# A change to a kernel

A Trainium2 kernel in raw Bass. Each change is traced through the code before it is run; then its result is given, and at the end why.

## The inputs

From the reference program:

~~~python
kernel_name = 'mk_xattn_ffn_d1_seqx_r2_2a8f8b'
~~~

The reference program's inputs, by name, type and shape:

~~~text
x: float32 [32, 256, 512]
ctx_1024: float32 [32, 256, 512]
mask_SxS2_bk0: bool [256, 256]
L0_xattn_wq: float32 [512, 512]
L0_xattn_bq: float32 [512]
L0_xattn_wk: float32 [512, 512]
L0_xattn_bk: float32 [512]
L0_xattn_wv: float32 [512, 512]
L0_xattn_bv: float32 [512]
L0_xattn_wo: float32 [512, 512]
L0_xattn_bo: float32 [512]
L0_ffn_w_gate: float32 [512, 8]
L0_ffn_c_fc: float32 [8, 512, 1536]
L0_ffn_c_proj: float32 [8, 768, 512]
~~~

## The kernel

This version passes the check below. Parts that the changes do not touch are left out, as marked.

~~~python
import concourse.bass as bass
from concourse import mybir
F32 = mybir.dt.float32
F32R = mybir.dt.float32r
I32 = mybir.dt.int32
U32 = mybir.dt.uint32
U8 = mybir.dt.uint8
ALU = mybir.AluOpType
ACT = mybir.ActivationFunctionType
X_AXIS = mybir.AxisListType.X
P = 128
BATCH, SEQ, D = 32, 256, 512
HEADS, DK = 16, 32
TILES = SEQ // P
DC = D // P
HPC = P // DK
TOKENS = BATCH * SEQ
EXPERTS, TOP_K, CAPACITY = 8, 2, 2048
DFF = 3 * D
GATE = DFF // 2
MC = GATE // P
SLOTS = CAPACITY // P
# ... lines 23 to 28 stand in the diff
SCALE = float(DK) ** -0.5
LAG = 3
PASSES = ((0, 0), (0, 1), (1, 0))
HALVES = 2
STACKED = 16 * len(PASSES) * HPC
W_ORDER = (1, 0, 2, 3)
def need(eng, sem, value):
    if isinstance(value, int) and value <= 0:
        return
    eng.wait_ge(sem, value)
def is_step(n, number):
    return isinstance(n, int) and n == number
def settle(eng):
    eng.nop(nofuse=True)
def attention_block(nc, x, ctx_t, mask, w_attn, b_qk, b_v, b_o, w_gate, out, xn2_rows, table):
# ... lines 44 to 47 left out
    with ExitStack() as stack:
        def sb(name, shape, dt=F32):
            return stack.enter_context(nc.sbuf_tensor(name, shape, dt))
        def ps(name, shape):
            return stack.enter_context(nc.psum_tensor(name, shape, F32))
        def sem(name):
            return stack.enter_context(nc.semaphore(name))
        w_hi = sb("w_hi", [P, 4, DC, D], F32R)
        w_lo = sb("w_lo", [P, 4, DC, D], F32R)
        w_parts = (w_hi, w_lo)
        wg = sb("wg", [P, DC, EXPERTS])
        bias_qk = sb("bias_qk", [P, 2, DC])
        bias_v = sb("bias_v", [P, D])
        bias_o = sb("bias_o", [P, D])
        mask_u8 = sb("mask_u8", [P, TILES, SEQ], U8)
        mask_add = sb("mask_add", [P, TILES, SEQ])
        row_any = sb("row_any", [P, TILES])
        ident = sb("ident", [P, P])
        before = sb("before", [P, P])
# ... lines 67 to 72 left out
        xin = sb("xin", [P, 2, TILES, D])
        xn = sb("xn", [P, TILES, D])
        xt = [sb("xt_hi", [P, DC, SEQ], F32R), sb("xt_lo", [P, DC, SEQ], F32R)]
        x_bo = sb("x_bo", [P, TILES, D])
        zeros = x_bo[:, 0, :]
        cin = sb("cin", [P, DC, SEQ])
        ct = [sb("ct_hi", [P, 2, DC, SEQ], F32R), sb("ct_lo", [P, 2, DC, SEQ], F32R)]
# ... lines 80 to 86 left out
        low = sb("low", [P, 4, TILES])
# ... lines 88 to 93 left out
        w_raw = [a.rearrange("p a t (c i) -> p (a t c) i", i=i).rearrange("p (c j) i -> p c (j i)", j=D // i)
# ... lines 95 to 114 left out
        place_i = sb("place_i", [P, TILES, TOP_K], I32)
        rec = sb("rec", [P, TILES, TOP_K, 2], I32)
# ... lines 117 to 121 left out
        setup_loaded = sem("setup_loaded")
        w_loaded = [sem(f"w_loaded{i}") for i in range(4)]
        w_hi_done = sem("w_hi_done")
        w_split = sem("w_split")
        pool_const = sem("pool_const")
        dve_const = sem("dve_const")
# ... lines 128 to 133 left out
        ln1_rstd = sem("ln1_rstd")
        xn_ready = sem("xn_ready")
        xt_full = sem("xt_full")
        xt_hi_done = sem("xt_hi_done")
        xt_split = sem("xt_split")
        ct_hi_done = sem("ct_hi_done")
        ct_split = sem("ct_split")
        xbo_ready = sem("xbo_ready")
# ... lines 142 to 147 left out
        stacked = [[sem(f"{name}_stacked{half}") for half in range(HALVES)] for name in "qk"]
# ... lines 149 to 179 left out
        rec_ready = sem("rec_ready")
        rec_stored = sem("rec_stored")
        def steps(eng, step):
            for n in range(-2, LOOPED):
                step(n, n % 2)
            with eng.Fori(LOOPED // 2, (BATCH - 3) // 2) as j:
                step(j * 2 + 1, 1, inner=True)
                step(j * 2 + 2, 0, inner=True)
            for n in range(BATCH - 3, BATCH + 1):
# ... lines 189 to 194 stand in the diff
        def has(n, inner, ahead):
            return inner or 0 <= n + ahead < BATCH
        def load_c(eng, n):
            need(eng, ct_split, n * DC)
            settle(eng)
# ... lines 200 to 216 stand in the diff
                    chunks = slice(half * DC // HALVES, (half + 1) * DC // HALVES)
                    need(sp, scored, (n - 1) * HEADS + (half + 1) * HEADS // HALVES)
                    settle(sp)
                    sp.wait_ge((q_ready, k_ready)[which], n * DC + (half + 1) * DC // HALVES)
                    for r in range(HPC):
                        for i, parts in enumerate(PASSES):
                            source = qk[parts[which]][r * DK:(r + 1) * DK, which, chunks, :]
                            sp.dma_start(stacks[which][i * DK:(i + 1) * DK, chunks, r, :].bitcast(F32),
                                         source.bitcast(F32)).then_inc(stacked[which][half], 16)
# ... lines 226 to 233 stand in the diff
                        for e in range(EXPERTS):
                            sp.dma_start(table[e * CAPACITY:(e + 1) * CAPACITY, :].rearrange(
                                "(p s) r -> p s r", p=P), default_rec[:, :, :]).then_inc(defaults_stored, 16)
                        sp.dma_start(out[TOKENS:TOKENS + P, :], zeros).then_inc(defaults_stored, 16)
                        sp.dma_start(xn2_rows[TOKENS:TOKENS + P, :], zeros).then_inc(defaults_stored, 16)
                        return
                    if has(n, inner, 0):
# ... lines 241 to 246 left out
                sp.wait_ge(defaults_stored, 16 * (EXPERTS + 2))
                sp.wait_ge(x2_stored, 16 * BATCH)
                sp.wait_ge(xn2_stored, 16 * BATCH)
            @block.gpsimd
            def _(pool):
                nc.gpsimd.memset(ident[:, :], 0.0).then_inc(pool_const, 1)
                nc.gpsimd.memset(before[:, :], 0.0).then_inc(pool_const, 1)
                nc.gpsimd.memset(zeros, 0.0).then_inc(pool_const, 1)
                nc.gpsimd.iota(default_rec[:, :, 0], pattern=[[0, SLOTS]], base=TOKENS,
                               channel_multiplier=1).then_inc(pool_const, 1)
                nc.gpsimd.iota(default_rec[:, :, 1], pattern=[[0, SLOTS]], base=0,
                               channel_multiplier=0).then_inc(pool_const, 1)
                nc.gpsimd.memset(half_pow[:, :], -0.5).then_inc(pool_const, 1)
                pool.wait_ge(pool_const, 6)
                nc.gpsimd.affine_select(out=ident[:, :], in_=ident[:, :], compare_op=ALU.not_equal, fill=1.0,
                                        base=0, pattern=[[-1, P]], channel_multiplier=1).then_inc(pool_const, 1)
                nc.gpsimd.affine_select(out=before[:, :], in_=before[:, :], compare_op=ALU.is_ge, fill=1.0,
                                        base=0, pattern=[[-1, P]], channel_multiplier=1).then_inc(pool_const, 1)
                nc.gpsimd.iota(expert_ids[:, :], pattern=[[1, EXPERTS]], base=0, channel_multiplier=0,
                               allow_small_or_imprecise_dtypes=True).then_inc(pool_const, 1)
                nc.gpsimd.iota(list_base[:, :, :], pattern=[[0, TILES], [CAPACITY, EXPERTS]], base=0,
# ... lines 268 to 273 stand in the diff
                    nc.gpsimd.tensor_scalar(shifted[:, which, :], moments[:, which, :, 1], LN_EPS, 0.0,
                                            ALU.add, ALU.add).then_inc(shift_done, 1)
                    pool.wait_ge(shift_done, count)
                    nc.gpsimd.tensor_tensor(rstd[:, which, :], shifted[:, which, :], half_pow[:, :],
                                            ALU.pow).then_inc(rstd_done, 1)
                def step(n, p, inner=False):
                    q = 1 - p
                    for s in range(HEADS):
                        g = n * HEADS + s
                        if (s == 0 and has(n, inner, -1)) or (s > 0 and has(n, inner, 0)):
                            r = (s - 1) % 4
                            pool.wait_ge(inverted, g)
                            settle(pool)
                            for t in range(TILES):
# ... lines 288 to 334 stand in the diff
                def step(n, p, inner=False):
                    q = 1 - p
# ... lines 337 to 347 stand in the diff
                            need(act, wo_full, n * TILES)
                        nc.scalar.copy(at[0][:, slot, :], attn_ps[slot % 2][:, 0:SEQ]).then_inc(at_hi_done, 1)
                    for s in range(HEADS):
                        g = n * HEADS + s
                        if tail if s < LAG else heads:
# ... lines 353 to 355 left out
                            nc.scalar.copy(probs_t[:, r], probs_t_ps[r][:, :, :]).then_inc(turned_copied, 1)
# ... lines 357 to 359 left out
                        if heads:
                            act.wait_ge(masked, g + 1)
                            need(act, turned, g - 3)
                            for t in range(TILES):
                                last = nc.scalar.activation(probs[:, s % 4, t, :], neg_scores[:, s % 2, t, :],
                                                            ACT.Exp, scale=-1.0, bias=low[:, s % 4, t:t + 1],
                                                            accum_out=row_sum[:, s % 4, t:t + 1])
                            last.then_inc(exped, 1)
                        if s in (0, 3) and proj:
                            t = s // 3
                            if t == 0:
                                need(act, q_full, (n + 1) * 2)
# ... lines 372 to 378 stand in the diff
                            settle(act)
                            act.dma_start(out_rows[n - 1], x2).then_inc(x2_stored, 16)
                        if s == 8 and tail:
# ... lines 382 to 388 stand in the diff
                            act.wait_ge((q_full, k_full)[which], (n + 1) * 2 + half + 1)
                            need(act, stacked[which][half], (n + 1) * STACKED)
                            if is_step(n, -1):
                                act.wait_ge(dve_const, 4)
                                act.wait_ge(setup_loaded, 80)
                            for i in range(2):
                                m = half * 2 + i
# ... lines 396 to 401 stand in the diff
                            attn_hi(n * DC + (s - LAG) // HPC - 1, (s - LAG) // HPC - 1)
                        if s in (9, 11) and tail:
# ... lines 404 to 406 left out
                            nc.scalar.copy(x2t[:, :, t * P:(t + 1) * P], bank_of(X, p)[:, :].rearrange(
                                "p (c i) -> p c i", c=DC)).then_inc(x2t_ready, 1)
                steps(act, step)
            @block.vector
# ... lines 411 to 426 stand in the diff
                    for t in range(TILES):
                        nc.vector.bn_stats(stats[:, which, t, :], source[:, t, :]).then_inc(chain, 1)
                    dve.wait_ge(chain, base + TILES)
                    settle(dve)
# ... lines 431 to 433 left out
                def normalise(which, source, dst, done):
                    for t in range(TILES):
                        last = nc.vector.tensor_scalar(dst[:, t, :], source[:, t, :], moments[:, which, t, 0:1],
                                                       rstd[:, which, t:t + 1], ALU.subtract, ALU.mult)
                    last.then_inc(done, 1)
                def step(n, p, inner=False):
                    q = 1 - p
                    heads = has(n, inner, 0)
                    proj = has(n, inner, 1)
                    tail = has(n, inner, -1)
                    def split_w(i):
                        m = W_ORDER[i]
                        dve.wait_ge(w_hi_done, i + 1)
                        nc.vector.scalar_tensor_tensor(w_lo[:, m, :, :], w_raw[i], 1.0 if m else -SCALE,
                                                       w_hi[:, m, :, :].bitcast(F32), ALU.mult,
# ... lines 449 to 454 stand in the diff
                            need(dve, attended, n * HEADS)
                        nc.vector.tensor_tensor(v[:, q, t, :], bank_of(Y, p)[:, :], bias_v[:, :],
                                                ALU.add).then_inc(v_ready, 1)
                    def attn_lo(group, slot):
                        dve.wait_ge(at_hi_done, group + 1)
                        nc.vector.tensor_tensor(at[1][:, slot, :], attn_ps[slot % 2][:, 0:SEQ],
                                                at[0][:, slot, :].bitcast(F32), ALU.subtract).then_inc(at_split, 1)
                    for s in range(HEADS):
# ... lines 463 to 478 left out
                        if s in (1, 4) and proj:
                            t = s // 3
                            dve.wait_ge(xt_hi_done, (n + 1) * TILES + t + 1)
                            nc.vector.tensor_tensor(xt[1][:, :, t * P:(t + 1) * P],
                                                    bank_of((X, Y)[t], p)[:, :].rearrange("p (c i) -> p c i", c=DC),
                                                    xt[0][:, :, t * P:(t + 1) * P].bitcast(F32),
                                                    ALU.subtract).then_inc(xt_split, 1)
                        if s - 1 in QK_AT and proj:
                            which, half, role = QK_AT[s - 1]
                            dve.wait_ge(qk_hi_done[which], (n + 1) * DC + half * 2 + 2)
                            for i in range(2):
                                m = half * 2 + i
                                nc.vector.scalar_tensor_tensor(
                                    qk[1][:, which, m, :], bank_of(role, p)[:, i * SEQ:(i + 1) * SEQ],
                                    bias_qk[:, which, m:m + 1], qk[0][:, which, m, :].bitcast(F32), ALU.add,
# ... lines 494 to 499 stand in the diff
                            attn_lo(n * DC + (s - LAG) // HPC - 1, (s - LAG) // HPC - 1)
                        if s in (4, 5) and tail:
# ... lines 502 to 508 stand in the diff
                        if s == 5 and tail:
                            dve.wait_ge(x2_ready, n * TILES)
                            settle(dve)
                            need(dve, xn2_ready, n - 1)
                            moments_of(1, ln2_step, (n - 1) * TILES, x2, ln2_var)
                        if s == 7 and tail:
                            dve.wait_ge(ln2_rstd, n)
                            need(dve, xn2_stored, (n - 1) * 16)
                            need(dve, x2t_full, (n - 1) * TILES)
# ... lines 518 to 532 stand in the diff
                            need(dve, rec_stored, (n - 1) * 16 * TILES * TOP_K)
                            need(dve, route_step, base)
                            need(dve, rec_ready, n - 1)
                            nc.vector.tensor_copy(logits[:, :, :], bank_of(X, p)[:, 0:TILES * EXPERTS].rearrange(
                                "p (t e) -> p t e", e=EXPERTS)).then_inc(logits_copied, 1)
                            dve.wait_ge(logits_copied, n)
                            settle(dve)
# ... lines 540 to 546 left out
                            nc.vector.tensor_tensor(fall[:, :, :], top[:, :, :],
                                                    top[:, :, 0:1].to_broadcast([P, TILES, 8]),
                                                    ALU.subtract).then_inc(fall_ready, 1)
                            dve.wait_ge(route_step, base + 4)
                            nc.vector.tensor_copy(top_id[:, :, :], top_at[:, :, 0:TOP_K]).then_inc(route_step, 1)
# ... lines 552 to 559 left out
                            nc.vector.tensor_tensor(member[:, :, :], chosen[:, :, 0, :], chosen[:, :, 1, :],
                                                    ALU.add).then_inc(member_ready, 1)
                        if s == 14 and tail:
                            base = (n - 1) * ROUTE + 7
                            dve.wait_ge(weight_exped, n)
                            nc.vector.tensor_reduce(weight_sum[:, :], weight_exp[:, :, :], X_AXIS,
                                                    ALU.add).then_inc(route_step, 1)
# ... lines 567 to 569 left out
                            nc.vector.tensor_tensor(rec[:, :, :, 1].bitcast(F32), weight_exp[:, :, 0:TOP_K],
                                                    weight_inv[:, :, None].to_broadcast([P, TILES, TOP_K]),
                                                    ALU.mult).then_inc(route_step, 1)
                            nc.vector.tensor_copy(rec[:, :, :, 0], tok_ids[:, :, None].to_broadcast(
                                [P, TILES, TOP_K])).then_inc(route_step, 1)
# ... lines 575 to 580 stand in the diff
                            base = (n - 1) * ROUTE + 12
                            dve.wait_ge(place_full, n)
                            places = bank_of(X, p)[:, 0:TILES * EXPERTS].rearrange("p (t e) -> p t e", e=EXPERTS)
                            nc.vector.tensor_scalar(over[:, :, :], places, float(CAPACITY), OVER, ALU.is_ge,
                                                    ALU.mult).then_inc(route_step, 1)
                            nc.vector.tensor_tensor(place[:, :, :], places, list_base[:, :, :],
                                                    ALU.add).then_inc(place_used, 1)
                            for t in range(TILES):
                                if t:
                                    dve.wait_ge(route_step, base + 2)
                                nc.vector.tensor_tensor(members_before[:, :], members_before[:, :], member[:, t, :],
                                                        ALU.add).then_inc(route_step, 1)
                            dve.wait_ge(place_used, n)
                            nc.vector.tensor_tensor(place[:, :, :], place[:, :, :], over[:, :, :],
                                                    ALU.add).then_inc(route_step, 1)
                            dve.wait_ge(route_step, base + 4)
                            for k in range(TOP_K):
                                last = nc.vector.tensor_tensor(place_k[:, :, k, :], chosen[:, :, k, :], place[:, :, :],
                                                               ALU.mult)
                            last.then_inc(place_step, 1)
                            dve.wait_ge(place_step, n * 2 - 1)
                            nc.vector.tensor_reduce(place_f[:, :, :], place_k[:, :, :, :], X_AXIS,
# ... lines 603 to 617 stand in the diff
                                                   ident[:, :])
                    last.then_inc(done, 1)
                def columns(bank, i, m, matrix, rhs):
                    first = True
                    for c in range(DC):
                        for a, b in PASSES:
                            last = nc.tensor.matmul(bank[:, i * SEQ:(i + 1) * SEQ],
# ... lines 625 to 640 left out
                def step(n, p, inner=False):
# ... lines 642 to 647 left out
                    for s in range(HEADS):
# ... lines 649 to 684 left out
                        if s == 0 and proj:
                            pe.wait_ge(xn_ready, n + 2)
                            need(pe, v_ready, (n + 1) * TILES)
                            transposed(bank_of(X, p), xn, 0, xt_full)
                        if s == 1 and proj:
                            if is_step(n, -1):
                                pe.wait_ge(w_split, 1)
# ... lines 692 to 701 left out
                            last.then_inc(k_full, 1)
                        if s == 3 and proj:
# ... lines 704 to 709 stand in the diff
                                pe.wait_ge(v_ready, BATCH * TILES)
                                need(pe, x2_ready, (n - 1) * TILES)
# ... lines 712 to 717 left out
                            rows(bank_of(Y, p), 3, at, 1, wo_full)
                        if s in (6, 7, 8) and proj:
# ... lines 720 to 726 stand in the diff
                                    pe.wait_ge(x2_ready, (n - 1) * TILES + m // 2 + 1)
                                elif m == 0:
# ... lines 729 to 740 left out
                            transposed(bank_of(X, p), xn2, 0, x2t_full)
                        if s == 11 and tail:
# ... lines 743 to 748 stand in the diff
                                    last = nc.tensor.matmul(bank_of(X, p)[:, t * EXPERTS:(t + 1) * EXPERTS],
                                                            x2t[:, c, t * P:(t + 1) * P], wg[:, c, :],
# ... lines 751 to 756 stand in the diff
                                pe.wait_ge(v_ready, (n + 1) * TILES + 1)
                            rows(bank_of(Y, p), 2, [part[:, q] for part in ct], 0 if s == 10 else 1, v_full,
# ... lines 759 to 769 left out
def expert_block(nc, c_fc, c_proj, out, xn2_rows, table):
    from contextlib import ExitStack
    with ExitStack() as stack:
        def sb(name, shape, dt=F32):
            return stack.enter_context(nc.sbuf_tensor(name, shape, dt))
        def ps(name, shape):
            return stack.enter_context(nc.psum_tensor(name, shape, F32))
# ... lines 777 to 784 stand in the diff
        gather_ids = sb("gather_ids", [P, SLOTS, 2], I32)
        recs = sb("recs", [P, SLOTS, 2], I32)
        xg = sb("xg", [P, 2, CT, D])
# ... lines 788 to 790 left out
        ht = [sb("ht_hi", [P, MC, CHUNK], F32R), sb("ht_lo", [P, MC, CHUNK], F32R)]
        y = sb("y", [P, CT, D])
        turn_ps = [ps(f"turn_ps{i}", [P, CHUNK]) for i in range(2)]
        a_ps = [ps(f"a_ps{i}", [P, CHUNK]) for i in range(2)]
        g_ps = [ps(f"g_ps{i}", [P, CHUNK]) for i in range(2)]
# ... lines 796 to 802 stand in the diff
        pj_hi_done = sem("pj_hi_done")
        pj_split = sem("pj_split")
        ids_ready = sem("ids_ready")
        recs_ready = sem("recs_ready")
        gathered = [sem(f"gathered{i}") for i in range(2)]
# ... lines 808 to 810 left out
        up_done = sem("up_done")
# ... lines 812 to 818 left out
        def experts(eng, expert):
            expert(0, False)
            with eng.Fori(1, EXPERTS - 1) as e:
                expert(e, False)
            expert(EXPERTS - 1, True)
        with nc.Block() as block:
            @block.sync
# ... lines 826 to 837 stand in the diff
                nc.gpsimd.memset(ident[:, :], 0.0).then_inc(ident_ready, 1)
                pool.wait_ge(ident_ready, 1)
# ... lines 840 to 842 left out
                def gather(q, i):
# ... lines 844 to 846 left out
                    for t in range(CT):
                        nc.gpsimd.indirect_dma_start(
                            out=xg[:, par, t, :], out_offset=None, in_=xn2_rows[:, :],
                            in_offset=bass.IndirectOffsetOnAxis(
                                ap=gather_ids[:, i * CT + t, 0:1].bitcast(U32), axis=0)).then_inc(gathered[par], 16)
# ... lines 852 to 854 left out
                def expert(e, final):
                    for i in range(CHUNKS):
                        q = e * CHUNKS + i
                        ahead = i < CHUNKS - 1 or not final
                        if i == CHUNKS - 1 and ahead:
                            for par in range(2):
                                pool.wait_ge(gathered[par], e * (8 * CT * CHUNKS) + 8 * CT * CHUNKS)
# ... lines 862 to 873 left out
                        for t in range(CT):
# ... lines 875 to 878 left out
                            nc.gpsimd.indirect_dma_start(
                                out=out[:, :],
                                out_offset=bass.IndirectOffsetOnAxis(
                                    ap=recs[:, i * CT + t, 0:1].bitcast(U32), axis=0),
                                in_=y[:, t, :], in_offset=None, compute_op=ALU.add).then_inc(added, 16)
                experts(pool, expert)
                need(pool, added, 16 * EXPERTS * SLOTS)
# ... lines 886 to 897 stand in the diff
                    nc.scalar.copy(pj[0][:, k, :], pj_raw[:, k, :]).then_inc(pj_hi_done, 1)
                def turn(q, par, c):
# ... lines 900 to 908 stand in the diff
                        q = e * CHUNKS + i
                        for m in range(MC):
                            if i == 0:
                                pj_hi(e, m)
                            if m >= MC - DC and (i < CHUNKS - 1 or not final):
                                turn(q + 1, (i + 1) % 2, m - (MC - DC))
# ... lines 915 to 920 left out
                            nc.scalar.copy(ht[0][:, m, :], hidden[:, m % 2, :]).then_inc(ht_hi_done, 1)
                        for t in range(CT):
# ... lines 923 to 928 left out
                            nc.scalar.activation(y[:, t, :], y_ps[t % 2][:, :], ACT.Copy,
                                                 scale=recs[:, i * CT + t, 1:2].bitcast(F32)).then_inc(y_ready, 1)
                experts(act, expert)
            @block.vector
            def _(dve):
                def low(dst, source, hi, done):
# ... lines 935 to 950 stand in the diff
                        q = e * CHUNKS + i
                        for m in range(MC):
                            if i == 0:
                                dve.wait_ge(pj_hi_done, e * MC + m + 1)
                                low(pj[1][:, m, :], pj_raw[:, m, :], pj[0][:, m, :], pj_split)
                            if m >= MC - DC and (i < CHUNKS - 1 or not final):
                                turn(q + 1, (i + 1) % 2, m - (MC - DC))
                            dve.wait_ge(silu_done, q * MC + m + 1)
                            nc.vector.tensor_tensor(hidden[:, m % 2, :], act_part[:, m % 2, :], g_ps[m % 2][:, :],
                                                    ALU.mult).then_inc(gated, 1)
                            dve.wait_ge(ht_hi_done, q * MC + m + 1)
# ... lines 962 to 967 left out
            def _(pe):
                pe.wait_ge(ident_ready, 2)
                def turn(q, e, i, c):
                    if c == 0:
                        pe.wait_ge(gathered[i % 2], e * (8 * CT * CHUNKS) + 16 * CT * (i // 2 + 1))
# ... lines 973 to 979 left out
                def expert(e, final):
                    for i in range(CHUNKS):
                        q = e * CHUNKS + i
                        need(pe, xt_split, q * DC + DC)
                        for m in range(MC):
                            if m >= MC - DC and i < CHUNKS - 1:
                                turn(q + 1, e, i + 1, m - (MC - DC))
                            elif m >= MC - DC and not final:
                                turn(q + 1, e + 1, 0, m - (MC - DC))
# ... lines 989 to 1000 stand in the diff
                            last.then_inc(up_done, 1)
                        if i == 0:
                            pe.wait_ge(pj_split, e * MC + MC)
                        for t in range(CT):
                            need(pe, y_ready, q * CT + t - 1)
                            first = True
                            for m in range(MC):
                                if t == 0:
                                    pe.wait_ge(ht_split, q * MC + m + 1)
# ... lines 1010 to 1016 left out
def build(nc, x, ctx_t, mask, w_attn, b_qk, b_v, b_o, w_gate, c_fc, c_proj, out):
    xn2_rows = nc.dram_tensor("xn2_rows", [TOKENS + P, D], F32, kind="Internal").ap()
    table = nc.dram_tensor("table", [EXPERTS * CAPACITY, 2], I32, kind="Internal").ap()
# ... lines 1020 to 1050 left out
~~~

## The check

Each version is built for the chip and then run in the instruction-level simulator with its race detector on. The run must end, and the outputs must be finite and agree with the reference within bounds. A version can fail by a data race, a semaphore race, a deadlock, NaN or inf, wrong values, a read of memory that it has not written, or a refusal by the build. The simulator fills memory that was never written with NaN and refuses most reads of bytes that still belong to an earlier tile.

## Change 1, to the kernel above

~~~diff
--- before.py
+++ after.py
@@ -23,6 +23,8 @@
 CHUNK = 512
 CT = CHUNK // P
 CHUNKS = CAPACITY // CHUNK
+PIECE = 2
+PIECES = MC // PIECE
 LN_EPS = 1e-5
 MASKED = 1e9
 OVER = float(1 << 20)
@@ -189,6 +191,7 @@
                 step(n, n % 2)
         X, Y = 0, 1
         QK_AT = {1: (1, 0, Y), 2: (1, 1, X), 7: (0, 0, X), 8: (0, 1, Y)}
+        WEIGHTS_AT = {1: 1, 6: 2, 9: 3}
         LOOPED = 3
         def bank_of(role, p):
             return (bank_a, bank_b)[(role + p) % 2]
@@ -200,17 +203,12 @@
             eng.dma_start(cin[:, :, :], ctx_t[n]).then_inc(c_loaded, 16)
         def load_x(eng, n, p):
             need(eng, xn_ready, n - 1)
-            need(eng, xbo_ready, n - 1)
+            need(eng, xbo_ready, (n - 1) * TILES)
             settle(eng)
             eng.dma_start(xin[:, p, :, :], x_rows[n]).then_inc(x_loaded[p], 16)
         with nc.Block() as block:
             @block.sync
             def _(sp):
-                sp.dma_start(wg[:, :, :], w_gate).then_inc(setup_loaded, 16)
-                sp.dma_start(bias_qk[:, :, :], b_qk).then_inc(setup_loaded, 16)
-                sp.dma_start(bias_v[:, :], b_v).then_inc(setup_loaded, 16)
-                sp.dma_start(bias_o[:, :], b_o).then_inc(setup_loaded, 16)
-                sp.dma_start(mask_u8[:, :, :], mask.rearrange("(t p) k -> p t k", p=P)).then_inc(setup_loaded, 16)
                 def load_w(i):
                     sp.dma_start(w_raw[i], w_attn[W_ORDER[i]]).then_inc(w_loaded[i], 16)
                 def stack_heads(which, n, half):
@@ -226,8 +224,13 @@
                 def step(n, p, inner=False):
                     if is_step(n, -2):
                         load_w(0)
+                        load_x(sp, 0, 0)
                         load_c(sp, 0)
-                        load_x(sp, 0, 0)
+                        sp.dma_start(wg[:, :, :], w_gate).then_inc(setup_loaded, 16)
+                        sp.dma_start(bias_qk[:, :, :], b_qk).then_inc(setup_loaded, 16)
+                        sp.dma_start(bias_v[:, :], b_v).then_inc(setup_loaded, 16)
+                        sp.dma_start(bias_o[:, :], b_o).then_inc(setup_loaded, 16)
+                        sp.dma_start(mask_u8[:, :, :], mask.rearrange("(t p) k -> p t k", p=P)).then_inc(setup_loaded, 16)
                         for i in range(1, 4):
                             load_w(i)
                         sp.wait_ge(pool_const, 8)
@@ -268,6 +271,15 @@
                                channel_multiplier=0, allow_small_or_imprecise_dtypes=True).then_inc(pool_const, 1)
                 nc.gpsimd.iota(tok_ids[:, :], pattern=[[P, TILES]], base=0, channel_multiplier=1,
                                allow_small_or_imprecise_dtypes=True).then_inc(pool_const, 1)
+                def records(count, i):
+                    t, k = divmod(i, TOP_K)
+                    pool.wait_ge(rec_ready, count)
+                    settle(pool)
+                    nc.gpsimd.indirect_dma_start(
+                        out=table[:, :],
+                        out_offset=bass.IndirectOffsetOnAxis(ap=place_i[:, t, k:k + 1].bitcast(U32), axis=0),
+                        in_=rec[:, t, k, :], in_offset=None, bounds_check=EXPERTS * CAPACITY - 1,
+                        oob_is_err=False).then_inc(rec_stored, 16)
                 def root(which, count, var_done, shift_done, rstd_done):
                     pool.wait_ge(var_done, count)
                     settle(pool)
@@ -288,47 +300,40 @@
                                 last = nc.gpsimd.tensor_scalar(probs[:, r, t, :], probs[:, r, t, :],
                                                                row_inv[:, r, t:t + 1], 1.0, ALU.mult, ALU.mult)
                             last.then_inc(normed, 1)
-                        if 1 <= s <= DC and has(n, inner, 2):
-                            c = s - 1
+                        if 9 <= s < 9 + DC and has(n, inner, 2):
+                            c = s - 9
                             b = n + 2
                             if c == 0:
                                 pool.wait_ge(c_loaded, n * 16 + 48)
                                 need(pool, v_full, TILES * (n + 1))
                                 settle(pool)
-                            nc.gpsimd.tensor_copy(ct[0][:, p, c, :], cin[:, c, :]).then_inc(ct_hi_done, 1)
+                            nc.gpsimd.tensor_scalar(ct[0][:, p, c, :], cin[:, c, :], 1.0, 1.0, ALU.mult,
+                                                    ALU.mult).then_inc(ct_hi_done, 1)
                             pool.wait_ge(ct_hi_done, b * DC + c + 1)
                             nc.gpsimd.tensor_tensor(ct[1][:, p, c, :], cin[:, c, :],
                                                     ct[0][:, p, c, :].bitcast(F32),
                                                     ALU.subtract).then_inc(ct_split, 1)
                         if s == 6 and has(n, inner, -1):
                             root(1, n, ln2_var, ln2_shift, ln2_rstd)
-                        if s == 7 and has(n, inner, 0):
+                        if s in (7, 8) and has(n, inner, 0):
+                            t = s - 7
                             pool.wait_ge(x_loaded[p], (n - p) * 8 + 16)
                             if is_step(n, 0):
                                 pool.wait_ge(setup_loaded, 80)
                                 pool.wait_ge(defaults_stored, 16 * (EXPERTS + 2))
                             need(pool, x2_ready, n * TILES)
                             settle(pool)
-                            for t in range(TILES):
-                                last = nc.gpsimd.tensor_tensor(x_bo[:, t, :], xin[:, p, t, :], bias_o[:, :], ALU.add)
-                            last.then_inc(xbo_ready, 1)
-                        if s == 11 and has(n, inner, 2):
+                            nc.gpsimd.tensor_tensor(x_bo[:, t, :], xin[:, p, t, :], bias_o[:, :],
+                                                    ALU.add).then_inc(xbo_ready, 1)
+                        if s == 13 and has(n, inner, 2):
                             root(0, n + 3, ln1_var, ln1_shift, ln1_rstd)
-                        if s == 15 and has(n, inner, -1):
-                            if is_step(n, 1):
+                        if s < TILES * TOP_K and has(n, inner, -2):
+                            if is_step(n, 2) and s == 0:
                                 pool.wait_ge(defaults_stored, 16 * (EXPERTS + 2))
-                            pool.wait_ge(rec_ready, n)
-                            settle(pool)
-                            for t in range(TILES):
-                                for k in range(TOP_K):
-                                    nc.gpsimd.indirect_dma_start(
-                                        out=table[:, :],
-                                        out_offset=bass.IndirectOffsetOnAxis(
-                                            ap=place_i[:, t, k:k + 1].bitcast(U32), axis=0),
-                                        in_=rec[:, t, k, :], in_offset=None,
-                                        bounds_check=EXPERTS * CAPACITY - 1,
-                                        oob_is_err=False).then_inc(rec_stored, 16)
+                            records(n - 1, s)
                 steps(pool, step)
+                for i in range(TILES * TOP_K):
+                    records(BATCH, i)
                 pool.wait_ge(rec_stored, 16 * TILES * TOP_K * BATCH)
             @block.scalar
             def _(act):
@@ -337,11 +342,13 @@
                     heads = has(n, inner, 0)
                     proj = has(n, inner, 1)
                     tail = has(n, inner, -1)
+                    def weights_hi(i):
+                        m = W_ORDER[i]
+                        act.wait_ge(w_loaded[i], 16)
+                        nc.scalar.activation(w_hi[:, m, :, :], w_raw[i], ACT.Copy,
+                                             scale=1.0 if m else -SCALE).then_inc(w_hi_done, 1)
                     if is_step(n, -2):
-                        for i, m in enumerate(W_ORDER):
-                            act.wait_ge(w_loaded[i], 16)
-                            nc.scalar.activation(w_hi[:, m, :, :], w_raw[i], ACT.Copy,
-                                                 scale=1.0 if m else -SCALE).then_inc(w_hi_done, 1)
+                        weights_hi(0)
                     def attn_hi(group, slot):
                         act.wait_ge(attended, group * HPC + HPC)
                         if slot == 0:
@@ -372,7 +379,7 @@
                             act.wait_ge(xt_full, (n + 1) * TILES + t + 1)
                             nc.scalar.copy(xt[0][:, :, t * P:(t + 1) * P], bank_of((X, Y)[t], p)[:, :].rearrange(
                                 "p (c i) -> p c i", c=DC)).then_inc(xt_hi_done, 1)
-                        if s == 5 and has(n, inner, 3):
+                        if s == 14 and has(n, inner, 3):
                             load_c(act, n + 3)
                         if s == 6 and tail:
                             act.wait_ge(x2_ready, n * TILES)
@@ -382,7 +389,7 @@
                             act.wait_ge(xn2_ready, n)
                             settle(act)
                             act.dma_start(xn2_out[n - 1], xn2).then_inc(xn2_stored, 16)
-                        if s == 8 and has(n, inner, 2) and not is_step(n, -2):
+                        if s == 9 and has(n, inner, 2) and not is_step(n, -2):
                             load_x(act, n + 2, p)
                         if s in QK_AT and proj:
                             which, half, role = QK_AT[s]
@@ -396,6 +403,8 @@
                                 nc.scalar.activation(qk[0][:, which, m, :],
                                                      bank_of(role, p)[:, i * SEQ:(i + 1) * SEQ], ACT.Identity,
                                                      bias=bias_qk[:, which, m:m + 1]).then_inc(qk_hi_done[which], 1)
+                        if is_step(n, -1) and s in WEIGHTS_AT:
+                            weights_hi(WEIGHTS_AT[s])
                         if s == LAG and tail:
                             attn_hi(n * DC - 1, DC - 1)
                         if s > LAG and (s - LAG) % HPC == 0 and heads:
@@ -411,16 +420,6 @@
             def _(dve):
                 nc.vector.memset(ones[:, :], 1.0).then_inc(dve_const, 1)
                 nc.vector.memset(members_before[:, :], 0.0).then_inc(dve_const, 1)
-                dve.wait_ge(setup_loaded, 80)
-                nc.vector.tensor_copy(mask_add[:, :, :], mask_u8[:, :, :]).then_inc(dve_const, 1)
-                nc.vector.tensor_scalar(bias_qk[:, 0, :], bias_qk[:, 0, :], -SCALE, None, ALU.mult).then_inc(dve_const, 1)
-                dve.wait_ge(dve_const, 4)
-                nc.vector.tensor_reduce(row_any[:, :], mask_add[:, :, :], X_AXIS, ALU.max).then_inc(dve_const, 1)
-                dve.wait_ge(dve_const, 5)
-                nc.vector.tensor_scalar(mask_add[:, :, :], mask_add[:, :, :], -MASKED, MASKED, ALU.mult,
-                                        ALU.add).then_inc(dve_const, 1)
-                dve.wait_ge(dve_const, 6)
-                dve.wait_ge(pool_const, 11)
                 ROUTE = 16
                 LN = 4
                 def moments_of(which, chain, base, source, var_done):
@@ -449,6 +448,16 @@
                                                        ALU.subtract).then_inc(w_split, 1)
                     if is_step(n, -2):
                         split_w(0)
+                        dve.wait_ge(setup_loaded, 80)
+                        nc.vector.tensor_copy(mask_add[:, :, :], mask_u8[:, :, :]).then_inc(dve_const, 1)
+                        nc.vector.tensor_scalar(bias_qk[:, 0, :], bias_qk[:, 0, :], -SCALE, None, ALU.mult).then_inc(dve_const, 1)
+                        dve.wait_ge(dve_const, 4)
+                        nc.vector.tensor_reduce(row_any[:, :], mask_add[:, :, :], X_AXIS, ALU.max).then_inc(dve_const, 1)
+                        dve.wait_ge(dve_const, 5)
+                        nc.vector.tensor_scalar(mask_add[:, :, :], mask_add[:, :, :], -MASKED, MASKED, ALU.mult,
+                                                ALU.add).then_inc(dve_const, 1)
+                        dve.wait_ge(dve_const, 6)
+                        dve.wait_ge(pool_const, 11)
                     def v_out(t):
                         dve.wait_ge(v_full, (n + 1) * TILES + t + 1)
                         if t == 0:
@@ -494,6 +503,8 @@
                                     ALU.subtract).then_inc((q_ready, k_ready)[which], 1)
                         if s == 0 and tail:
                             attn_lo(n * DC - 2, DC - 2)
+                        if is_step(n, -1) and s in WEIGHTS_AT:
+                            split_w(WEIGHTS_AT[s])
                         if s == LAG and tail:
                             attn_lo(n * DC - 1, DC - 1)
                         if s > LAG + 1 and (s - LAG) % HPC == 1 and heads:
@@ -502,7 +513,7 @@
                             t = s - 4
                             dve.wait_ge(wo_full, n * TILES - TILES + t + 1)
                             if t == 0:
-                                dve.wait_ge(xbo_ready, n)
+                                dve.wait_ge(xbo_ready, n * TILES)
                                 need(dve, logits_full, n - 1)
                             nc.vector.tensor_tensor(x2[:, t, :], bank_of((X, Y)[t], p)[:, :], x_bo[:, t, :],
                                                     ALU.add).then_inc(x2_ready, 1)
@@ -518,15 +529,11 @@
                             normalise(1, x2, xn2, xn2_ready)
                         if s == 11 and proj:
                             v_out(0)
-                        if s == 10 and has(n, inner, 2):
+                        if s == 12 and has(n, inner, 2):
                             dve.wait_ge(x_loaded[p], (n - p) * 8 + 32)
                             settle(dve)
                             need(dve, xn_ready, n + 2)
                             moments_of(0, ln1_step, (n + 2) * TILES, xin[:, p], ln1_var)
-                        if s == 12 and has(n, inner, 2):
-                            dve.wait_ge(ln1_rstd, n + 3)
-                            need(dve, xt_full, (n + 2) * TILES)
-                            normalise(0, xin[:, p], xn, xn_ready)
                         if s == 13 and tail:
                             base = (n - 1) * ROUTE
                             dve.wait_ge(logits_full, n)
@@ -575,6 +582,10 @@
                             dve.wait_ge(route_step, base + 4)
                             nc.vector.tensor_scalar(tok_ids[:, :], tok_ids[:, :], float(SEQ), None,
                                                     ALU.add).then_inc(route_step, 1)
+                        if s == 14 and has(n, inner, 2):
+                            dve.wait_ge(ln1_rstd, n + 3)
+                            need(dve, xt_full, (n + 2) * TILES)
+                            normalise(0, xin[:, p], xn, xn_ready)
                         if s == 15 and proj:
                             v_out(1)
                         if s == 15 and tail:
@@ -603,15 +614,10 @@
                                                     ALU.add).then_inc(place_step, 1)
                             dve.wait_ge(place_step, n * 2)
                             nc.vector.tensor_copy(place_i[:, :, :], place_f[:, :, :]).then_inc(rec_ready, 1)
-                    if is_step(n, -2):
-                        for i in range(1, 4):
-                            split_w(i)
                 steps(dve, step)
             @block.tensor
             def _(pe):
                 pe.wait_ge(pool_const, 11)
-                pe.wait_ge(dve_const, 6)
-                pe.wait_ge(setup_loaded, 80)
                 def transposed(bank, source, t, done):
                     for c in range(DC):
                         last = nc.tensor.transpose(bank[:, c * P:(c + 1) * P], source[:, t, c * P:(c + 1) * P],
@@ -704,6 +710,8 @@
                             pe.wait_ge(k_ready, (n + 1) * DC + 2)
                             transposed(bank_of(Y, p), xn, 1, xt_full)
                         if s == 4 and tail:
+                            if is_step(n, 1):
+                                pe.wait_ge(w_split, 4)
                             if proj:
                                 pe.wait_ge(k_ready, (n + 1) * DC + DC)
                             else:
@@ -720,7 +728,7 @@
                             m = s - 6
                             if m == 0:
                                 if is_step(n, -1):
-                                    pe.wait_ge(w_split, 4)
+                                    pe.wait_ge(w_split, 2)
                                 pe.wait_ge(xt_split, (n + 1) * TILES + 2)
                             if m % 2 == 0:
                                 if tail:
@@ -743,6 +751,9 @@
                             pe.wait_ge(x2t_ready, (n - 1) * TILES + 1)
                             transposed(bank_of(X, p), xn2, 1, x2t_full)
                         if s == 13 and tail:
+                            if is_step(n, 1):
+                                pe.wait_ge(setup_loaded, 80)
+                                pe.wait_ge(dve_const, 6)
                             pe.wait_ge(x2t_ready, n * TILES)
                             for t in range(TILES):
                                 for c in range(DC):
@@ -751,6 +762,8 @@
                                                             start=(c == 0), stop=(c == DC - 1))
                             last.then_inc(logits_full, 1)
                         if s in (10, 12, 14, 15) and proj:
+                            if is_step(n, -1) and s == 10:
+                                pe.wait_ge(w_split, 3)
                             if s == 10:
                                 pe.wait_ge(q_ready, (n + 1) * DC + DC)
                             if s == 12:
@@ -777,8 +790,8 @@
         def sem(name):
             return stack.enter_context(nc.semaphore(name))
         ident = sb("ident2", [P, P])
-        fc_raw = sb("fc_raw", [P, DC, DFF])
-        fc = [sb("fc_hi", [P, DC, DFF], F32R), sb("fc_lo", [P, DC, DFF], F32R)]
+        fc_raw = sb("fc_raw", [P, DC * 2, GATE])
+        fc = [sb("fc_hi", [P, DC * 2, GATE], F32R), sb("fc_lo", [P, DC * 2, GATE], F32R)]
         pj_raw = sb("pj_raw", [P, MC, D])
         pj = [sb("pj_hi", [P, MC, D], F32R), sb("pj_lo", [P, MC, D], F32R)]
         lists = sb("lists", [P, EXPERTS, SLOTS, 2], I32)
@@ -796,7 +809,7 @@
         y_ps = [ps(f"y_ps{i}", [P, D]) for i in range(2)]
         ident_ready = sem("ident_ready")
         lists_loaded = sem("lists_loaded")
-        fc_loaded = sem("fc_loaded")
+        fc_loaded = [sem(f"fc_loaded{j}") for j in range(PIECES)]
         pj_loaded = sem("pj_loaded")
         fc_hi_done = sem("fc_hi_done")
         fc_split = sem("fc_split")
@@ -826,12 +839,27 @@
             def _(sp):
                 sp.dma_start(lists[:, :, :, :], table.rearrange("(e p s) r -> p e s r", p=P, s=SLOTS)).then_inc(
                     lists_loaded, 16)
-                sp.dma_start(fc_raw[:, :, :], c_fc[0]).then_inc(fc_loaded, 16)
+                def load_fc(e, j):
+                    cols = slice(j * PIECE * P, (j + 1) * PIECE * P)
+                    sp.dma_start(fc_raw[:, :, cols], c_fc[e].rearrange(
+                        "p c (h i) -> p (c h) i", h=2)[:, :, cols]).then_inc(fc_loaded[j], 16)
+                load_fc(0, 0)
+                sp.wait_ge(gathered[0], 16 * CT)
+                for j in range(1, PIECES):
+                    load_fc(0, j)
                 sp.dma_start(pj_raw[:, :, :], c_proj[0]).then_inc(pj_loaded, 16)
                 with sp.Fori(1, EXPERTS) as e:
-                    sp.wait_ge(fc_split, e * MC)
-                    sp.dma_start(fc_raw[:, :, :], c_fc[e]).then_inc(fc_loaded, 16)
+                    for j in range(PIECES):
+                        if j == 0:
+                            sp.wait_ge(fc_split, e * MC)
+                            settle(sp)
+                        sp.wait_ge(up_done, e * (CHUNKS * MC) - (CHUNKS - j) * MC + MC // 2)
+                        settle(sp)
+                        load_fc(e, j)
                     sp.wait_ge(pj_split, e * MC)
+                    settle(sp)
+                    sp.wait_ge(up_done, e * (CHUNKS * MC) - MC + MC // 2)
+                    settle(sp)
                     sp.dma_start(pj_raw[:, :, :], c_proj[e]).then_inc(pj_loaded, 16)
             @block.gpsimd
             def _(pool):
@@ -886,12 +914,10 @@
             @block.scalar
             def _(act):
                 def fc_hi(e, m):
-                    act.wait_ge(fc_loaded, e * 16 + 16)
+                    act.wait_ge(fc_loaded[m // PIECE], e * 16 + 16)
                     need(act, up_done, e * (CHUNKS * MC) + (m + 1 - MC))
-                    for half in (0, GATE):
-                        last = nc.scalar.copy(fc[0][:, :, half + m * P:half + (m + 1) * P],
-                                              fc_raw[:, :, half + m * P:half + (m + 1) * P])
-                    last.then_inc(fc_hi_done, 1)
+                    cols = slice(m * P, (m + 1) * P)
+                    nc.scalar.copy(fc[0][:, :, cols], fc_raw[:, :, cols]).then_inc(fc_hi_done, 1)
                 def pj_hi(e, k):
                     act.wait_ge(pj_loaded, e * 16 + 16)
                     need(act, down_done, e * SLOTS)
@@ -900,9 +926,10 @@
                     need(act, up_done, (q - 1) * MC)
                     act.wait_ge(turned, q * DC + c + 1)
                     nc.scalar.copy(xt[0][:, par, c, :], turn_ps[c % 2][:, :]).then_inc(xt_hi_done, 1)
+                fc_hi(0, 0)
                 for c in range(DC):
                     turn(0, 0, c)
-                for m in range(MC):
+                for m in range(1, MC):
                     fc_hi(0, m)
                 def expert(e, final):
                     for i in range(CHUNKS):
@@ -935,16 +962,15 @@
                     nc.vector.tensor_tensor(dst, source, hi.bitcast(F32), ALU.subtract).then_inc(done, 1)
                 def fc_lo(e, m):
                     dve.wait_ge(fc_hi_done, e * MC + m + 1)
-                    for half in (0, GATE):
-                        cols = [part[:, :, half + m * P:half + (m + 1) * P] for part in (fc[1], fc_raw, fc[0])]
-                        last = nc.vector.tensor_tensor(cols[0], cols[1], cols[2].bitcast(F32), ALU.subtract)
-                    last.then_inc(fc_split, 1)
+                    cols = slice(m * P, (m + 1) * P)
+                    low(fc[1][:, :, cols], fc_raw[:, :, cols], fc[0][:, :, cols], fc_split)
                 def turn(q, par, c):
                     dve.wait_ge(xt_hi_done, q * DC + c + 1)
                     low(xt[1][:, par, c, :], turn_ps[c % 2][:, :], xt[0][:, par, c, :], xt_split)
+                fc_lo(0, 0)
                 for c in range(DC):
                     turn(0, 0, c)
-                for m in range(MC):
+                for m in range(1, MC):
                     fc_lo(0, m)
                 def expert(e, final):
                     for i in range(CHUNKS):
@@ -989,12 +1015,12 @@
                             if i == 0:
                                 pe.wait_ge(fc_split, e * MC + m + 1)
                             need(pe, gated, q * MC + m - 1)
-                            for bank, half in ((a_ps[m % 2], 0), (g_ps[m % 2], GATE)):
+                            for bank, half in ((a_ps[m % 2], 0), (g_ps[m % 2], 1)):
                                 first = True
                                 for c in range(DC):
                                     for a, b in PASSES:
                                         last = nc.tensor.matmul(bank[:, :],
-                                                                fc[a][:, c, half + m * P:half + (m + 1) * P],
+                                                                fc[a][:, c * 2 + half, m * P:(m + 1) * P],
                                                                 xt[b][:, i % 2, c, :], start=first,
                                                                 stop=(c == DC - 1 and (a, b) == PASSES[-1]))
                                         first = False
~~~

### Trace

1. Hunks in order.
 - Constants: `PIECE = 2`, `PIECES = MC // PIECE`, plus `WEIGHTS_AT`.
 - `load_x`: its `xbo_ready` count becomes `(n - 1) * TILES`.
 - SP: setup loads move behind `load_w(0)`, x and c.
 - Pool: `records` split over s = 0..3 of the next step; ct split moves to s 9..12 with `tensor_scalar`; `x_bo` is split over s 7 and 8; the LN1 root moves to s 13.
 - ACT: `weights_hi` is spread out; `load_c` moves to s 14, `load_x` to s 9.
 - DVE: constants go after `split_w(0)`; `split_w` 1..3 go to s 1, 6, 9 of step -1; LN1 moments to s 12, normalise to s 14.
 - PE: start waits removed; `w_split` 2, 3, 4, `setup_loaded` and `dve_const` waits added later.
 - Experts: `fc_raw` and `fc` become [P, 8, 768]; `fc_loaded` becomes three semaphores; SP loads by piece; piece 0 is split before the first turns.

2. `xbo_ready` now rises by 2 a tile. Pool step n brings it to (n+1)*2. ACT at step n calls `load_x(n + 2)`, which waits for (n+1)*2, so both halves of `xin[:, p]` for tile n have been read. DVE's x2 at step n waits for n*TILES, both halves of tile n-1. Overwriting `x_bo` waits for `x2_ready` n*2. In step 0 the s 7 half waits for `defaults_stored`, so `zeros` is no longer being read. Every use of the semaphore was rescaled.

3. Can ACT at s 9 wait on Pool for ever? Pool s 8 waits for `inverted` n*16+8, which concerns heads 0..7, whose exps ACT issued by s 7. At n = -2, SP's `load_x(sp, 0, 0)` needs non-positive values and goes at once. n = -1 loads tile 1. No cycle appears in the printed lines.

4. LN1 chain. n = -2, p = 0: DVE s 12 waits for `x_loaded[0]` at -16+32 = 16. n = -1, p = 1: `x_loaded[1]` at 16. n = 29 loads tile 31, the last. Pool root at s 13 raises `ln1_rstd` to n+3; DVE waits for that at s 14. The old spacing 10/11/12 is kept as 12/13/14. Normalise overwrites `xn` behind `need(dve, xt_full, (n + 2) * TILES)`, both transposes of tile n+1. PE's next use waits `xn_ready` n+2, counted at its own step. The wait on `weight_exped` now precedes normalise, but Pool s 13 does not depend on it.

5. ct and cin. Pool step n handles b = n+2; `c_loaded` values are 16, 32, 48 for n = -2, -1, 0. ACT's `load_c(n + 3)` at s 14 waits for `ct_split` (n+3)*4, which Pool reaches at s 12 of the same step, after both reads of `cin`. The overwritten parity p held tile n, whose v matmuls are covered by `v_full` TILES*(n+1); k matmuls were issued earlier on PE, and the Trainium skill's TensorE page states that MATMULs complete in program order. The `tensor_scalar` by 1.0 is SBUF to SBUF on GpSimd, from fp32 `cin` into the F32R `ct[0]`, with the same two `ALU.mult` as in `normed`. `ct_hi_done` is waited for before the subtraction.

6. Records. Step n, s 0..3 calls `records(n - 1, s)`. n = 2 stores count 1; n = 32 stores count 31; the tail loop stores 32. Total 32*4*16, as the last wait says. Do DVE's rewrites of `rec` and `place_i` overtake the scatters? DVE step n s 13 waits `rec_stored` (n-1)*64, exactly the records up to n-1, before s 14 writes `rec` and s 15 writes `place_i`. Count n cannot be scattered before `rec_ready` n, so no later increment fills that wait. Pool s 0..3 waits on DVE's step n-1, s 15. This closes.

7. Weights. `W_ORDER` is (1, 0, 2, 3). PE k at s 1 waits `w_split` 1 (m = 1). q at s 6 waits 2 (m = 0). v at s 10 waits 3 (m = 2). wo at step 1 s 4 waits 4 (m = 3). All match. On step -1, ACT s 1 first does k half 0, then `weights_hi(1)`; DVE s 1 does the xt split, then `split_w(1)` with `w_hi_done` 2. PE's k half 1 at s 2 needs nothing from DVE beyond that. At s 6 DVE waits for ACT s 6, which needs no q result; q follows on PE. At s 9 both engines have q's last half behind or ahead without needing weight 3. No deadlock.

8. Is `w_raw` still intact at step -1? It is a set of views `for a` over other 4-D buffers of 2048 words per partition; the list itself is left out. Buffers of that kind written at step 0 are safe: `probs` exps wait for `masked`, which DVE raises after s 9. `v` is first written by `v_out(0)` at DVE s 11, which waits for `v_full`, raised by PE at s 10 behind its `w_split` 3 wait. A view of `qk` would be safe only as index 0, which is split at step -2 before k is written. The printed lines do not settle the list; they show no conflict.

9. Removed PE start waits. `ident` and `before` still come under `pool_const` 11. `wg` is read first in the logits, now behind `setup_loaded` 80 at n = 1; `dve_const` 6 there covers `ones` for the place matmuls that follow the logits. `bias_qk` is scaled before ACT's `dve_const` 4 wait, which stays with its `setup_loaded` 80. `bias_v` and `mask_add` are used by DVE after its own waits. DVE's constant block waits only on loads, so ACT's `weights_hi(0)` releases it.

10. Expert pieces. MC = 6, so three pieces of 256 columns. `"p c (h i) -> p (c h) i"` gives row c*2+h with h = 0 for the first 768 columns; PE reads `c * 2 + half` with half 0 into `a_ps`, 1 into `g_ps`, the former addresses. Merging c and h in DRAM needs c's stride to be 1536; `c_fc` is passed in with shape [P, DC, DFF] per expert, and its construction is not printed. Sizes are unchanged at 6144 words. `fc_hi` and `fc_lo` each increment once per m, as before.

11. Loads. At start SP waits `gathered[0]` at 64; Pool needs only lists for that, and PE's turns need no fc beyond piece 0. ACT `fc_hi(0, 0)` waits only piece 0, issued ahead. DVE's order of `fc_lo(0, 0)`, turns, rest equals ACT's. For e = 1: `fc_split` 6 means every lo of expert 0 has read `fc_raw`, and each lo follows its hi. Then `up_done` 24-24+3 = 3, 9, 15, then 21 for pj: all within expert 0's 24, none requiring the new weights. For e = 7: 147, 153, 159, 165 of 168. ACT waits `fc_loaded[m // PIECE]` at e*16+16, one DMA per expert per semaphore, so no partial counts mix. `pj_split` e*6 guards `pj_raw`.

12. Weighing. All counts, ring slots and parities in the printed lines agree. The riskiest access is the late read of `w_raw[1..3]` in step -1; `split_w(WEIGHTS_AT[s])` at s 9 comes ahead of step 0's `masked`, which orders ACT's exps behind it, and `v_out(0)` at s 11 is ordered behind PE's `w_split` 3 wait by `v_full`. What remains open is the unseen alias list and the DRAM layout behind the `(c h)` merge. The forecast is a pass.

Verdict before the run: it passes the check (chance of passing: 77 in 100).

### Result

The version passed the check.

## Why change 1 passed

A near version failed with a semaphore race:

~~~text
SemaphoreRace: SP (I-8605) increments semaphore 170:fc_loaded from 16 to 32 and is not ordered after Activation (I-9309)'s wait for it >= 16, which can be met by SP (I-8603) (incremented it to 16) and also by this update: on hardware the wait may pass after either.
~~~

From that version to this one:

~~~diff
--- before.py
+++ after.py
@@ -810,5 +810,5 @@
         ident_ready = sem("ident_ready")
         lists_loaded = sem("lists_loaded")
-        fc_loaded = sem("fc_loaded")
+        fc_loaded = [sem(f"fc_loaded{j}") for j in range(PIECES)]
         pj_loaded = sem("pj_loaded")
         fc_hi_done = sem("fc_hi_done")
@@ -843,5 +843,5 @@
                     cols = slice(j * PIECE * P, (j + 1) * PIECE * P)
                     sp.dma_start(fc_raw[:, :, cols], c_fc[e].rearrange(
-                        "p c (h i) -> p (c h) i", h=2)[:, :, cols]).then_inc(fc_loaded, 16)
+                        "p c (h i) -> p (c h) i", h=2)[:, :, cols]).then_inc(fc_loaded[j], 16)
                 load_fc(0, 0)
                 sp.wait_ge(gathered[0], 16 * CT)
@@ -915,5 +915,5 @@
             def _(act):
                 def fc_hi(e, m):
-                    act.wait_ge(fc_loaded, e * (16 * PIECES) + (m // PIECE + 1) * 16)
+                    act.wait_ge(fc_loaded[m // PIECE], e * 16 + 16)
                     need(act, up_done, e * (CHUNKS * MC) + (m + 1 - MC))
                     cols = slice(m * P, (m + 1) * P)
~~~

The easiest place to break is the expert weights, which now arrive in three pieces. `load_fc(0, 0)` is issued first, pieces 1 and 2 follow after `gathered[0]`, and no line orders them after Activation's first wait.

With one `fc_loaded`, that wait for 16 could be met by piece 0 or by the next piece. The message says this: SP (I-8605) raises the count from 16 to 32 and is "not ordered after Activation (I-9309)'s wait". I-8603 is likely piece 0 and I-8605 piece 1.

`fc_loaded[m // PIECE]` with `e * 16 + 16` gives each piece its own count. A semaphore then rises once an expert. Its next rise waits for `sp.wait_ge(fc_split, e * MC)`, which follows DVE's low parts, ACT's copies and so ACT's waits.

The hazard is in the message and in the Trainium skill's DMA page: a semaphore shared by two DMAs in flight can reach a partial count before the first has landed, so a wait for less than their total calls for one semaphore per in-flight slot, unless the later increment is ordered after that wait or after the increments that the wait counted. The chip was not run. The kernel before the change used one `fc_loaded` with one DMA an expert, the next behind `fc_split`.

Overwriting is covered separately: `fc_split` 6 precedes any refill of `fc_raw` at e = 1.

The trace in hindsight. The forecast was right. Step 11 decided it: one DMA per expert per semaphore, with the refill behind `fc_split` 6. Its values 3, 9, 15, 21 and 147, 153, 159, 165 recount correctly.

Step 9 is false in "DVE's constant block waits only on loads": it also waits for `dve_const` 4, 5, 6 and `pool_const` 11, and `split_w(0)` before it waits for `w_hi_done` 1. Pool raises 11 without waiting for DVE, so no cycle follows.

Step 1 overstates "piece 0 is split before the first turns": `fc_hi(0, 0)` and `fc_lo(0, 0)` cover only m = 0, half of piece 0's two column blocks, and m = 1 is split after the turns. Nothing later in the trace rests on this.

Step 8 rested on the left-out `w_raw` list and step 10 on the unprinted `c_fc` layout. The pass settles both in the simulator only.

To carry over. When one DMA is cut into pieces that are in flight together, check that each piece a consumer waits for by itself, before the total, has its own semaphore, and that the semaphore's next increment is ordered after that wait or after the increments that the wait counted.
